# Routing stage on VectorE (row one-hots, share splitting) and the first row gathers of the expert stage

A Trainium2 kernel in raw Bass, reviewed for correctness before it was run.

## The reference

~~~python
import numpy as np
import jax
import jax.numpy as jnp
def _softmax(x, axis=-1):
    return jax.nn.softmax(x, axis=axis)
def _gelu(x):
    return jax.nn.gelu(x, approximate=True)
def _silu(x):
    return jax.nn.silu(x)
def _sigmoid(x):
    return jax.nn.sigmoid(x)
def _layernorm(x, axis=-1, eps=1e-05):
    m = jnp.mean(x, axis=axis, keepdims=True)
    v = jnp.var(x, axis=axis, keepdims=True)
    return (x - m) / jnp.sqrt(v + eps)
def _scatter_add(tgt, idx, src, axis=0):
    return tgt.at[idx].add(src)
def _segment_sum(src, seg, n):
    return jax.ops.segment_sum(src, seg, n)
kernel_name = 'mk_decoder_postln_d1_seqx_r4_b63617'
def setup_inputs(seed: int=0):
    np.random.seed(seed)
    _w = jnp.asarray
    def _rec_inputs():
        import jax
        import jax.numpy as jnp
        _rk = jax.random.key(seed)
        x = -0.0002928 + 1 * jax.random.normal(jax.random.fold_in(_rk, 1), (16, 128, 256), jnp.float32)
        _lenS = 128 - jax.random.randint(jax.random.fold_in(_rk, 7), (16,), 0, max(1, 128 // 4) + 1, jnp.int32)
        _lenS2 = 128 - jax.random.randint(jax.random.fold_in(_rk, 8), (16,), 0, max(1, 128 // 4) + 1, jnp.int32)
        _ctx_1024P = jax.random.normal(jax.random.fold_in(_rk, 11), (16, 16, 256), jnp.float32)
        _ctx_1024c = jax.random.dirichlet(jax.random.fold_in(_rk, 511), 0.3 * jnp.ones((16,), jnp.float32), (16, 128))
        _ctx_1024t = jnp.einsum('bsk,bkd->bsd', _ctx_1024c, _ctx_1024P)
        _ctx_1024t = _ctx_1024t * jax.lax.rsqrt(jnp.mean(jnp.square(_ctx_1024t)) + 1e-12) * 0.953939
        ctx_1024 = -1.39393e-06 + 0.999914 * (_ctx_1024t + 0.3 * jax.random.normal(jax.random.fold_in(_rk, 611), (16, 128, 256), jnp.float32))
        return (x, ctx_1024)
    x, ctx_1024 = _rec_inputs()
    def _L0_attn_setup():
        import jax, jax.numpy as jnp
        import numpy as np
        B, T, C = (4, 512, 256)
        def wkv(k, v, w, u, reverse):
            def step(carry, kv):
                num, den, mx = carry
                k_t, v_t = kv
                ku = k_t + u
                m = jnp.maximum(mx, ku)
                e1 = jnp.exp(mx - m)
                e2 = jnp.exp(ku - m)
                y = (e1 * num + e2 * v_t) / (e1 * den + e2)
                mw = mx + w
                mn = jnp.maximum(mw, k_t)
                e1s = jnp.exp(mw - mn)
                e2s = jnp.exp(k_t - mn)
                return ((e1s * num + e2s * v_t, e1s * den + e2s, mn), y)
            z = jnp.zeros_like(k[:, 0])
            init = (z, z, jnp.full_like(z, -1e+38))
            ks = jnp.swapaxes(k, 0, 1)
            vs = jnp.swapaxes(v, 0, 1)
            _, ys = jax.lax.scan(step, init, (ks, vs), reverse=reverse)
            return jnp.swapaxes(ys, 0, 1)
        key = jax.random.key(seed)
        k1, k2, k3, k4, k5, k6, k7 = jax.random.split(key, 7)
        x = jax.random.normal(k1, (B, T, C), dtype=jnp.float32)
        rkv_w = jax.random.normal(k2, (6 * C, C), dtype=jnp.float32) / np.sqrt(C)
        out_w = jax.random.normal(k3, (C, 2 * C), dtype=jnp.float32) / np.sqrt(2 * C)
        time_decay = jax.random.uniform(k4, (C,), jnp.float32, -6.0, -5.0)
        time_first = jax.random.uniform(k5, (C,), jnp.float32, -3.0, 0.0)
        time_decay_rev = jax.random.uniform(k6, (C,), jnp.float32, -6.0, -5.0)
        time_first_rev = jax.random.uniform(k7, (C,), jnp.float32, -3.0, 0.0)
        return {'x': x, 'rkv_w': rkv_w, 'out_w': out_w, 'time_decay': time_decay, 'time_first': time_first, 'time_decay_rev': time_decay_rev, 'time_first_rev': time_first_rev}
    _L0_attn_all = _L0_attn_setup()
    _L0_attn_in = {k: v for k, v in _L0_attn_all.items() if k in ('rkv_w', 'out_w', 'time_decay', 'time_first', 'time_decay_rev', 'time_first_rev')}
    del _L0_attn_all
    def _L0_xattn_setup():
        import jax, jax.numpy as jnp
        import numpy as np
        H = 16
        D_MODEL = 256
        D_K = D_MODEL // H
        def _split_heads(x, B, S):
            return x.reshape(B, S, H, D_K).transpose(0, 2, 1, 3)
        key = jax.random.key(seed)
        ks = jax.random.split(key, 11)
        B, S, D = (2, 512, D_MODEL)
        sc = 1.0 / np.sqrt(D)
        return {'query': jax.random.normal(ks[0], (B, S, D), jnp.float32), 'key': jax.random.normal(ks[1], (B, S, D), jnp.float32), 'value': jax.random.normal(ks[2], (B, S, D), jnp.float32), 'Wq': jax.random.normal(ks[3], (D, D), jnp.float32) * sc, 'bq': jnp.zeros((D,), jnp.float32), 'Wk': jax.random.normal(ks[4], (D, D), jnp.float32) * sc, 'bk': jnp.zeros((D,), jnp.float32), 'Wv': jax.random.normal(ks[5], (D, D), jnp.float32) * sc, 'bv': jnp.zeros((D,), jnp.float32), 'Wo': jax.random.normal(ks[6], (D, D), jnp.float32) * sc, 'bo': jnp.zeros((D,), jnp.float32)}
    _L0_xattn_all = _L0_xattn_setup()
    _L0_xattn_in = {k: v for k, v in _L0_xattn_all.items() if k in ('Wq', 'bq', 'Wk', 'bk', 'Wv', 'bv', 'Wo', 'bo')}
    del _L0_xattn_all
    def _L0_ffn_setup():
        import jax, jax.numpy as jnp
        import numpy as np
        H, KVH, HD, D = (8, 2, 128, 256)
        E, TOPK, FFN = (8, 2, 896)
        THETA, EPS = (1000000.0, 1e-05)
        NBITS, GS = (4, 128)
        QMAX = float(2 ** NBITS - 1)
        NEG = -1e+30
        def qgroup(w):
            shp = w.shape
            w2 = w.reshape(-1, GS)
            wmax = jnp.max(w2, -1, keepdims=True)
            wmin = jnp.min(w2, -1, keepdims=True)
            scales = jnp.clip(wmax - wmin, 1e-05, None) / QMAX
            base = jnp.clip(jnp.round(-wmin / scales), 0.0, QMAX)
            wq = (jnp.clip(jnp.round(w2 / scales) + base, 0.0, QMAX) - base) * scales
            return wq.reshape(shp)
        def rms(x, g):
            return x * jax.lax.rsqrt(jnp.mean(x * x, -1, keepdims=True) + EPS) * g
        def rot_half(x):
            h = x.shape[-1] // 2
            return jnp.concatenate([-x[..., h:], x[..., :h]], axis=-1)
        key = jax.random.key(seed)
        ks = jax.random.split(key, 12)
        B, S = (2, 256)
        n = lambda k, s: 0.02 * jax.random.normal(k, s, dtype=jnp.float32)
        return {'hidden_states': jax.random.normal(ks[0], (B, S, D), dtype=jnp.float32), 'w_q': n(ks[1], (H * HD, D)), 'w_k': n(ks[2], (KVH * HD, D)), 'w_v': n(ks[3], (KVH * HD, D)), 'w_o': n(ks[4], (D, H * HD)), 'g1': jnp.ones((D,), jnp.float32), 'g2': jnp.ones((D,), jnp.float32), 'w_gate': n(ks[5], (E, D)), 'w1': n(ks[6], (E, FFN, D)), 'w3': n(ks[7], (E, FFN, D)), 'w2': n(ks[8], (E, D, FFN))}
    _L0_ffn_all = _L0_ffn_setup()
    _L0_ffn_in = {k: v for k, v in _L0_ffn_all.items() if k in ('w_q', 'w_k', 'w_v', 'w_o', 'g1', 'g2', 'w_gate', 'w1', 'w3', 'w2')}
    del _L0_ffn_all
    return {'x': x, 'ctx_1024': ctx_1024, 'L0_attn_rkv_w': _L0_attn_in['rkv_w'], 'L0_attn_out_w': _L0_attn_in['out_w'], 'L0_attn_time_decay': _L0_attn_in['time_decay'], 'L0_attn_time_first': _L0_attn_in['time_first'], 'L0_attn_time_decay_rev': _L0_attn_in['time_decay_rev'], 'L0_attn_time_first_rev': _L0_attn_in['time_first_rev'], 'L0_xattn_Wq': _L0_xattn_in['Wq'], 'L0_xattn_bq': _L0_xattn_in['bq'], 'L0_xattn_Wk': _L0_xattn_in['Wk'], 'L0_xattn_bk': _L0_xattn_in['bk'], 'L0_xattn_Wv': _L0_xattn_in['Wv'], 'L0_xattn_bv': _L0_xattn_in['bv'], 'L0_xattn_Wo': _L0_xattn_in['Wo'], 'L0_xattn_bo': _L0_xattn_in['bo'], 'L0_ffn_w_q': _L0_ffn_in['w_q'], 'L0_ffn_w_k': _L0_ffn_in['w_k'], 'L0_ffn_w_v': _L0_ffn_in['w_v'], 'L0_ffn_w_o': _L0_ffn_in['w_o'], 'L0_ffn_g1': _L0_ffn_in['g1'], 'L0_ffn_g2': _L0_ffn_in['g2'], 'L0_ffn_w_gate': _L0_ffn_in['w_gate'], 'L0_ffn_w1': _L0_ffn_in['w1'], 'L0_ffn_w3': _L0_ffn_in['w3'], 'L0_ffn_w2': _L0_ffn_in['w2']}
def reference(x, ctx_1024, L0_attn_rkv_w, L0_attn_out_w, L0_attn_time_decay, L0_attn_time_first, L0_attn_time_decay_rev, L0_attn_time_first_rev, L0_xattn_Wq, L0_xattn_bq, L0_xattn_Wk, L0_xattn_bk, L0_xattn_Wv, L0_xattn_bv, L0_xattn_Wo, L0_xattn_bo, L0_ffn_w_q, L0_ffn_w_k, L0_ffn_w_v, L0_ffn_w_o, L0_ffn_g1, L0_ffn_g2, L0_ffn_w_gate, L0_ffn_w1, L0_ffn_w3, L0_ffn_w2):
    import jax
    import jax.numpy as jnp
    def _L0_attn_ref(x, rkv_w, out_w, time_decay, time_first, time_decay_rev, time_first_rev):
        import jax, jax.numpy as jnp
        import numpy as np
        B, T, C = (4, 512, 256)
        def wkv(k, v, w, u, reverse):
            def step(carry, kv):
                num, den, mx = carry
                k_t, v_t = kv
                ku = k_t + u
                m = jnp.maximum(mx, ku)
                e1 = jnp.exp(mx - m)
                e2 = jnp.exp(ku - m)
                y = (e1 * num + e2 * v_t) / (e1 * den + e2)
                mw = mx + w
                mn = jnp.maximum(mw, k_t)
                e1s = jnp.exp(mw - mn)
                e2s = jnp.exp(k_t - mn)
                return ((e1s * num + e2s * v_t, e1s * den + e2s, mn), y)
            z = jnp.zeros_like(k[:, 0])
            init = (z, z, jnp.full_like(z, -1e+38))
            ks = jnp.swapaxes(k, 0, 1)
            vs = jnp.swapaxes(v, 0, 1)
            _, ys = jax.lax.scan(step, init, (ks, vs), reverse=reverse)
            return jnp.swapaxes(ys, 0, 1)
        b, t, c = x.shape
        rkv = jnp.einsum('btc,dc->btd', x, rkv_w).reshape(b, t, 2, 3, c)
        r_f, k_f, v_f = (rkv[:, :, 0, 0], rkv[:, :, 0, 1], rkv[:, :, 0, 2])
        r_b, k_b, v_b = (rkv[:, :, 1, 0], rkv[:, :, 1, 1], rkv[:, :, 1, 2])
        out_f = jax.nn.sigmoid(r_f) * wkv(k_f, v_f, -jnp.exp(time_decay), time_first, False)
        out_b = jax.nn.sigmoid(r_b) * wkv(k_b, v_b, -jnp.exp(time_decay_rev), time_first_rev, True)
        out_cat = jnp.concatenate([out_f, out_b], axis=-1)
        return jnp.einsum('btd,cd->btc', out_cat, out_w)
    def _L0_xattn_ref(query, key, value, Wq, bq, Wk, bk, Wv, bv, Wo, bo):
        import jax, jax.numpy as jnp
        import numpy as np
        H = 16
        D_MODEL = 256
        D_K = D_MODEL // H
        def _split_heads(x, B, S):
            return x.reshape(B, S, H, D_K).transpose(0, 2, 1, 3)
        B, S, D = query.shape
        q = _split_heads(query @ Wq + bq, B, S)
        k = _split_heads(key @ Wk + bk, B, key.shape[1])
        v = _split_heads(value @ Wv + bv, B, value.shape[1])
        scores = jnp.einsum('bhqd,bhkd->bhqk', q, k) / jnp.sqrt(jnp.asarray(D_K, q.dtype))
        p_attn = jax.nn.softmax(scores, axis=-1)
        x = jnp.einsum('bhqk,bhkd->bhqd', p_attn, v)
        x = x.transpose(0, 2, 1, 3).reshape(B, S, H * D_K)
        return x @ Wo + bo
    def _L0_ffn_ref(hidden_states, w_q, w_k, w_v, w_o, g1, g2, w_gate, w1, w3, w2):
        import jax, jax.numpy as jnp
        import numpy as np
        H, KVH, HD, D = (8, 2, 128, 256)
        E, TOPK, FFN = (8, 2, 896)
        THETA, EPS = (1000000.0, 1e-05)
        NBITS, GS = (4, 128)
        QMAX = float(2 ** NBITS - 1)
        NEG = -1e+30
        def qgroup(w):
            shp = w.shape
            w2 = w.reshape(-1, GS)
            wmax = jnp.max(w2, -1, keepdims=True)
            wmin = jnp.min(w2, -1, keepdims=True)
            scales = jnp.clip(wmax - wmin, 1e-05, None) / QMAX
            base = jnp.clip(jnp.round(-wmin / scales), 0.0, QMAX)
            wq = (jnp.clip(jnp.round(w2 / scales) + base, 0.0, QMAX) - base) * scales
            return wq.reshape(shp)
        def rms(x, g):
            return x * jax.lax.rsqrt(jnp.mean(x * x, -1, keepdims=True) + EPS) * g
        def rot_half(x):
            h = x.shape[-1] // 2
            return jnp.concatenate([-x[..., h:], x[..., :h]], axis=-1)
        B, S, _ = hidden_states.shape
        T = B * S
        xn = rms(hidden_states, g1)
        q = (xn @ qgroup(w_q).T).reshape(B, S, H, HD).transpose(0, 2, 1, 3)
        k = (xn @ qgroup(w_k).T).reshape(B, S, KVH, HD).transpose(0, 2, 1, 3)
        v = (xn @ qgroup(w_v).T).reshape(B, S, KVH, HD).transpose(0, 2, 1, 3)
        k = qgroup(k)
        pos = jnp.arange(S, dtype=jnp.float32)
        inv = 1.0 / THETA ** (jnp.arange(0, HD, 2, dtype=jnp.float32) / HD)
        freqs = pos[:, None] * inv[None, :]
        emb = jnp.concatenate([freqs, freqs], axis=-1)
        cos = jnp.cos(emb)[None, None]
        sin = jnp.sin(emb)[None, None]
        q = q * cos + rot_half(q) * sin
        k = k * cos + rot_half(k) * sin
        rep = H // KVH
        k = jnp.repeat(k, rep, axis=1)
        v = jnp.repeat(v, rep, axis=1)
        v = qgroup(v)
        scores = jnp.einsum('bhqd,bhkd->bhqk', q, k) / np.float32(np.sqrt(HD))
        causal = jnp.tril(jnp.ones((S, S), dtype=bool))
        scores = jnp.where(causal[None, None], scores, NEG)
        attn = jax.nn.softmax(scores, axis=-1)
        o = jnp.einsum('bhqk,bhkd->bhqd', attn, v).transpose(0, 2, 1, 3).reshape(B, S, H * HD)
        h = hidden_states + o @ qgroup(w_o).T
        hn = rms(h, g2).reshape(T, D)
        logits = hn @ w_gate.T
        probs = jax.nn.softmax(logits, axis=-1)
        tv, ti = jax.lax.top_k(probs, TOPK)
        tv = tv / jnp.sum(tv, axis=-1, keepdims=True)
        rw = jnp.zeros((T, E), hn.dtype).at[jnp.arange(T)[:, None], ti].set(tv)
        moe = jnp.zeros((T, D), hn.dtype)
        for e in range(E):
            up = jax.nn.silu(hn @ qgroup(w1[e]).T) * (hn @ qgroup(w3[e]).T)
            moe = moe + rw[:, e:e + 1] * (up @ qgroup(w2[e]).T)
        return h + moe.reshape(B, S, D)
    x = _layernorm(x + _L0_attn_ref(x, L0_attn_rkv_w, L0_attn_out_w, L0_attn_time_decay, L0_attn_time_first, L0_attn_time_decay_rev, L0_attn_time_first_rev), axis=-1)
    x = _layernorm(x + _L0_xattn_ref(x, ctx_1024, ctx_1024, L0_xattn_Wq, L0_xattn_bq, L0_xattn_Wk, L0_xattn_bk, L0_xattn_Wv, L0_xattn_bv, L0_xattn_Wo, L0_xattn_bo), axis=-1)
    x = _layernorm(x + _L0_ffn_ref(x, L0_ffn_w_q, L0_ffn_w_k, L0_ffn_w_v, L0_ffn_w_o, L0_ffn_g1, L0_ffn_g2, L0_ffn_w_gate, L0_ffn_w1, L0_ffn_w3, L0_ffn_w2), axis=-1)
    return x
_drawn_inputs = setup_inputs
def setup_inputs(seed=0):
    import zlib
    import numpy as np
    out = dict(_drawn_inputs(seed))
    spreads = {'L0_xattn_bq': (0.0, 0.396),
     'L0_xattn_bk': (0.0, 0.8),
     'L0_xattn_bv': (0.0, 0.1),
     'L0_xattn_bo': (0.0, 0.1),
     'L0_ffn_g1': (1.0, 0.6),
     'L0_ffn_g2': (1.0, 0.6)}
    factors = {'L0_attn_time_decay': 8.0,
     'L0_attn_time_first': 6.195,
     'L0_attn_time_decay_rev': 8.0,
     'L0_attn_time_first_rev': 5.555,
     'L0_ffn_w_q': 8.0,
     'L0_ffn_w_k': 8.0,
     'L0_ffn_w_gate': 5.075,
     'L0_ffn_w1': 4.604,
     'L0_ffn_w3': 4.524,
     'L0_ffn_w2': 4.525}
    for name, (base, spread) in spreads.items():
        noise = np.random.default_rng([zlib.crc32(name.encode()), seed]).standard_normal(out[name].shape)
        drawn = base * np.exp(spread * noise) if base else spread * noise
        out[name] = jnp.asarray(drawn.astype(out[name].dtype))
    for name, factor in factors.items():
        out[name] = (out[name] * factor).astype(out[name].dtype)
    return out
~~~

## The kernel before

This version passed the check below.

Parts that the change does not touch are left out, as marked.

~~~python
from contextlib import ExitStack
import numpy as np
import concourse.bass as bass
from concourse import mybir
F32 = mybir.dt.float32
I32 = mybir.dt.int32
BF16 = mybir.dt.bfloat16
ALU = mybir.AluOpType
ACT = mybir.ActivationFunctionType
AX = mybir.AxisListType
P = 128
B, S, D = 16, 128, 256
TOK = B * S
DC = D // P
GROUPS, GB = 4, 4
GT = GB * S
UNITS = 4
XH, XK = 16, 16
HALF, QUAD = 8, 4
BAND = QUAD * XK
QH, KVH, HD = 8, 2, 128
REP = QH // KVH
E, FFN = 8, 896
FC = FFN // P
LEVELS = 15.0
TILES = 14
NUMBERS = 3 + E
LATE = 5
PREPARED = NUMBERS - LATE
WHOLES = 2 * E
ROWS = P
BLOCKS = (2 * TOK + E * (ROWS - 1)) // ROWS
JOB = TILES * P
BANKS_JOB = 4
MAGIC = 12582912.0
LOWEST = -1e38
MASKED = -1e30
EPS = 1e-5
C_ID, C_COS, C_SIN, C_MASK, C_BEFORE, C_ONES, C_HEAD = 0, 128, 256, 384, 512, 640, 768
C_IOTA, C_TOKEN, C_LANE = 776, 784, 800
C_PLACE, C_SPARE = 928, 960
C_END = 999
class Steps:
# ... lines 44 to 52 left out
    def done(self, turns, per):
        assert self.at == per, f"{self.at} steps a turn, not {per}"
        self.start += turns * per
        self.base, self.at = self.start, 0
def wide(ap, n):
    p, a = ap.shape
    return ap.rearrange("p (a o) -> p a o", o=1).to_broadcast([p, a, n])
def each(ap, n):
    p, w = ap.shape
    return ap.rearrange("p (o w) -> p o w", o=1).to_broadcast([p, n, w])
class Shared:
    def __init__(self, nc, t, out, top):
        self.nc, self.t, self.out, self.top = nc, t, out, top
        self.steps = {}
        def dram(name, shape, dt=F32):
            return nc.dram_tensor(name, shape, dt, kind="Internal").ap()
# ... lines 69 to 75 left out
        self.banks = top.enter_context(nc.psum_tensor("banks", [P, 8, 512], F32))
# ... lines 77 to 93 left out
        self.row_loaded = [self.semaphore(f"row_loaded{j}") for j in range(2)]
        self.res_loaded = [self.semaphore(f"res_loaded{j}") for j in range(2)]
        self.attend_loads = self.semaphore("attend_loads")
# ... lines 97 to 104 left out
        self.whole_in = [self.semaphore(f"whole_in{j}") for j in range(2)]
        self.cross_loads = self.semaphore("cross_loads")
        self.rows_in = [self.semaphore(f"rows_in{j}") for j in range(2)]
# ... lines 108 to 119 left out
        self.first_loads = self.semaphore("first_loads")
        self.mix_loads = self.semaphore("mix_loads")
        self.group_in = self.semaphore("group_in")
        self.begun = self.semaphore("begun")
        self.begins = {stage: n + 1 for n, stage in enumerate(("mix", "cross", "attend", "route"))}
        self.s_consts = self.semaphore("s_consts")
        self.s_fill = self.semaphore("s_fill")
        self.s_held = self.semaphore("s_held")
    def semaphore(self, name):
        return self.top.enter_context(self.nc.semaphore(name))
    def buffer(self, stack, name, shape, dt=F32):
        return stack.enter_context(self.nc.sbuf_tensor(name, [P] + shape, dt))
    def begin(self, sp, stage):
        sp.sem_inc(self.begun, 1)
    def load_mix_half(self, sp, src, dst, c, loads):
# ... lines 135 to 151 left out
    def load_cross_rows(self, sp, j, n):
        sp.dma_start(self.x_in[j][:, :], self.mixed_d[bass.ds(n * S, S), :]).then_inc(self.rows_in[j], 16)
        sp.dma_start(self.ctx_t[j][:, :, :], self.t["ctx_t"].rearrange("(c p) n -> p c n", p=P)[
            :, :, bass.ds(n * S, S)]).then_inc(self.rows_in[j], 16)
    def load_whole(self, sp, j, n):
        sp.dma_start(self.whole_raw[j][:, :, :], self.t["weight_jobs"][bass.ds(NUMBERS + n, 1)].rearrange(
            "o p (a b) -> (o p) a b", a=TILES)).then_inc(self.whole_in[j], 16)
    def load_attend_rows(self, sp, dst, sem, n):
        sp.dma_start(dst[:, :], self.crossed_d[bass.ds(n * S, S), :]).then_inc(sem, 16)
    def load_attend_weights(self, sp):
        t = self.t
# ... lines 163 to 168 left out
MAX, MIN, SCALE, INV, BASE, LOW, HIGH, TMP = range(8)
BIAS, NEG_MIN, SHIFT = LOW, MIN, HIGH
# ... lines 171 to 189 left out
def prep_stage(k):
# ... lines 191 to 197 left out
    k.raw_in = raw_in = [k.semaphore(f"raw_in{j}") for j in range(3)]
    stored = [k.semaphore(f"stored{j}") for j in range(3)]
    k.scale_ready = scale_ready = k.semaphore("scale_ready")
    k.rounded = rounded = k.semaphore("rounded")
    k.clipped = clipped = k.semaphore("clipped")
    k.tiles_turned = tiles_turned = k.semaphore("tiles_turned")
    k.bank_read = bank_read = k.semaphore("bank_read")
    k.dequantised = dequantised = k.semaphore("dequantised")
# ... lines 206 to 316 left out
def mix_stage(k):
# ... lines 318 to 320 left out
    LOADS, FIRST_LOADS = 5, 4
# ... lines 322 to 335 left out
    decay_ready = k.semaphore("decay_ready")
    rkv_ready = k.semaphore("rkv_ready")
    vr_ready = k.semaphore("vr_ready")
    gaps_ready = k.semaphore("gaps_ready")
    weights_ready = k.semaphore("weights_ready")
    new_ready = k.semaphore("new_ready")
    scans_ready = k.semaphore("scans_ready")
    sums_ready = k.semaphore("sums_ready")
    unit_done = k.semaphore("unit_done")
    unit_joined = k.semaphore("unit_joined")
    mix_var = k.semaphore("mix_var")
    mix_scale = k.semaphore("mix_scale")
    mix_normed = k.semaphore("mix_normed")
    mix_stored = k.semaphore("mix_stored")
    N = GROUPS * UNITS
    rows_out = banks[:, 6:8, :].rearrange("p m (b d) -> p (m b) d", b=2)
    FROM_PAST, FROM_NEW, OLD, NOW = range(4)
    EDGES, INNER = slice(0, 4, 3), slice(1, 3)
    def in_groups(emit, eng, st=None, per=None):
        for u in range(UNITS):
            emit(u, u, 0, True, False)
# ... lines 357 to 446 left out
    def scalar(act):
        st = k.steps["act"]
        def begin(u, n):
            take_gate(act, u, n)
            soften(u, n)
# ... lines 452 to 506 left out
    def vector(dve):
        st = k.steps["dve"]
        def gaps(u, n):
# ... lines 510 to 524 left out
            dve.scalar_tensor_tensor(out=now, in0=keys, scalar=first[:, u:u + 1], in1=before,
                                     op0=ALU.add, op1=ALU.subtract).then_inc(gaps_ready, 1)
        def scans(u, n):
            p = u % 2
# ... lines 529 to 545 left out
        def norm(g):
# ... lines 547 to 556 left out
            st.wait()
            dve.tensor_scalar(ln_eps[:, :], ln_mean[:, :, 1], EPS, None, ALU.add).then_inc(mix_var, 1)
        def norm_rows(g):
            dve.wait_ge(mix_scale, g + 1)
# ... lines 561 to 605 left out
def cross_stage(k):
# ... lines 607 to 632 left out
    scale_ready = k.semaphore("whole_scale_ready")
    rounded = k.semaphore("whole_rounded")
    clipped = k.semaphore("whole_clipped")
    whole_ready = k.semaphore("whole_ready")
    whole_turned = k.semaphore("whole_turned")
    whole_read = k.semaphore("whole_read")
    whole_stored = [k.semaphore(f"whole_stored{j}") for j in range(2)]
    steps_stored = [k.semaphore(f"whole_steps_stored{j}") for j in range(2)]
    assert WHOLES == B
    ROUNDS = 4
    ROUND_PARTS = (range(0, 2), range(2, 8), range(8, TILES))
    x_turned = k.semaphore("cross_x_turned")
    x_t_ready = k.semaphore("x_t_ready")
    qk_ready = k.semaphore("qk_ready")
    qk_read = k.semaphore("qk_read")
    v_ready = k.semaphore("v_ready")
    v_read = k.semaphore("v_read")
    spread_ready = k.semaphore("spread_ready")
    bias_added = k.semaphore("bias_added")
    scores_ready = k.semaphore("scores_ready")
    scores_read = k.semaphore("scores_read")
    exp_ready = k.semaphore("exp_ready")
    probs_turned = k.semaphore("probs_turned")
    probs_t_ready = k.semaphore("probs_t_ready")
    heads_summed = k.semaphore("heads_summed")
    heads_ready = k.semaphore("heads_ready")
    heads_turned = k.semaphore("heads_turned")
    heads_t_ready = k.semaphore("heads_t_ready")
    joined_ready = k.semaphore("joined_ready")
    cross_var = k.semaphore("cross_var")
    cross_scale = k.semaphore("cross_scale")
    cross_normed = k.semaphore("cross_normed")
    k.cross_stored = [k.semaphore(f"cross_stored{j}") for j in range(2)]
    LOADS = 7
    TURNS = B // 2
    TURN, QK, V, SCORES, PROBS_T, HEADS = 0, 1, 2, 3, 5, 7
    joined_read = k.semaphore("joined_read")
    def in_steps(emit, eng, st=None, per=None):
        emit(0, 0, -1, False, 2)
        if st:
# ... lines 673 to 682 left out
    def sync(sp):
        def store(j, n):
            sp.wait_ge(cross_normed, n + 1)
            sp.dma_start(k.crossed_d[bass.ds(n * S, S), :], crossed[j][:, :]).then_inc(k.cross_stored[j], 16)
        def store_steps(j, n):
            sp.wait_ge(scale_ready, n + 1)
            sp.dma_start(k.steps_d[bass.ds(n, 1)].rearrange("o p a -> (o p) a"), stat[j][:, SCALE, :]).then_inc(
                steps_stored[j], 16)
        def store_whole(j, n):
# ... lines 692 to 725 left out
    def tensor(pe):
# ... lines 727 to 729 left out
        pe.sem_inc(probs_turned, 4)
        def front(j, n, i, begin=False):
            pe.wait_ge(rows_in[j], 32 * i + 32)
            if not begin:
                pe.wait_ge(heads_t_ready, n)
# ... lines 735 to 754 left out
            last.then_inc(v_ready, 1)
        def scores(j, h, n, begin=False):
            pe.wait_ge(spread_ready, 2 * n + h + 1)
            if not begin:
# ... lines 759 to 921 left out
    def gpsimd(pool):
# ... lines 923 to 925 left out
        def spread_keys(j, h, n):
            pool.wait_ge(qk_read, n + 1)
            pool.wait_ge(scores_ready, 2 * n + h + 1)
            pool.tensor_tensor(spread[h][:, :, :], each(k_t[j][:, h, :], QUAD), wide(head_mask, S),
                               ALU.mult).then_inc(spread_ready, 1)
        def add_bias(j, n, i, begin=False):
            pool.wait_ge(rows_in[j], 32 * i + 32)
            if not begin:
                pool.wait_ge(joined_read, n)
# ... lines 935 to 962 left out
    def vector(dve):
# ... lines 964 to 968 left out
        def peaks(h, n):
# ... lines 970 to 973 left out
            dve.wait_ge(probs_turned, 4 * n + 2 * h + 2)
            dve.tensor_tensor(probs[h][:, :, :], chunk, wide(peak[h][:, :], S), ALU.subtract).then_inc(scores_read, 1)
        def normalise(j, n):
            dve.wait_ge(heads_summed, n + 1)
            all_heads = banks[:, HEADS, 0:XH * (XK + 1)].rearrange("p (h d) -> p h d", h=XH)
            st.did(dve.reciprocal(total[:, :], all_heads[:, :, XK]))
            st.wait()
            dve.tensor_tensor(heads[j][:, :, :], all_heads[:, :, 0:XK], wide(total[:, :], XK), ALU.mult).then_inc(
                heads_ready, 1)
        def join_stats(j, n):
# ... lines 984 to 988 left out
        def join_norm(j, n, i):
            dve.wait_ge(cross_scale, n + 1)
            dve.wait_ge(k.cross_stored[j], 16 * i + 16)
            dve.tensor_scalar(crossed[j][:, :], joined[j][:, :], ln[j][:, 6:7], ln[j][:, 9:10],
                              ALU.subtract, ALU.mult).then_inc(cross_normed, 1)
        def range_of(j, n, i):
            dve.wait_ge(raw_in[j], 16 * i + 16)
# ... lines 996 to 1044 left out
def attend_stage(k):
    nc, t, banks = k.nc, k.t, k.banks
    weights, gate_w, gains = k.attend_w, k.gate_w, k.gains
    QKV = (QH + 2 * KVH) * HD
# ... lines 1049 to 1053 left out
    k.expert_loads = k.semaphore("expert_loads")
    k.steps_loaded = k.semaphore("steps_loaded")
    late_peaked = k.semaphore("late_peaked")
# ... lines 1057 to 1086 left out
    s = {n: k.semaphore(n) for n in names}
    k.logits_read = k.semaphore("logits_read")
    row_in, row_res, row_loaded, res_loaded = k.row_in, k.row_res, k.row_loaded, k.res_loaded
    attend_stored = [k.semaphore(f"attend_stored{j}") for j in range(2)]
    k.summed_in = summed_in = [k.semaphore(f"summed_in{j}") for j in range(2)]
    LOADS, TURNS = 6, B // 2
    TURN, Q, KV, PROBS_T, Q_T = 0, 1, 3, 4, 6
    HALF_HD = HD // 2
# ... lines 1095 to 1097 left out
    HALF = (range(0, 8), range(8, TILES))
    PARTS = ((range(0, 4), range(4, 7)), (range(7, 11), range(11, TILES)))
# ... lines 1100 to 1105 left out
    def sync(sp):
# ... lines 1107 to 1114 left out
        def element(j, n, i, rows=True, res=True):
# ... lines 1116 to 1119 left out
            sp.wait_ge(s["parts_ready"], n + 3)
            sp.dma_start(k.normed_d[bass.ds(n * S, S), :], parts[j][:, :, :].rearrange("p a d -> p (a d)")).then_inc(
                attend_stored[j], 16)
            sp.wait_ge(s["residual_ready"], n + 1)
            sp.dma_start(k.summed_d[bass.ds(n * S, S), :], residual[j][:, :]).then_inc(summed_in[j], 16)
            if res:
                k.load_attend_rows(sp, row_res[j], res_loaded[j], n + 2)
# ... lines 1127 to 1132 left out
        sp.wait_ge(k.s_consts, 16)
        sp.dma_start(k.summed_d[TOK:TOK + ROWS, :], k.consts[:, 0:D]).then_inc(summed_in[0], 16)
        sp.sem_inc(summed_in[1], 16)
        load_late(0)
# ... lines 1137 to 1147 left out
    X_FIRST, Q_FIRST = 1, (1, 4)
# ... lines 1149 to 1158 left out
    def tensor(pe):
# ... lines 1160 to 1162 left out
        def turn_x(n, at=Q_T):
# ... lines 1164 to 1166 left out
            last.then_inc(s["xn_turned"], 1)
        def project_kv(n, begin=False):
            pe.wait_ge(s["xn_t_ready"], n + 1)
            if not begin:
# ... lines 1171 to 1277 left out
    def scalar(act):
# ... lines 1279 to 1315 left out
        def take_logits(n):
            act.wait_ge(s["logits_ready"], n + 1)
            act.copy(k.logits[:, bass.ds(n, 1), :], banks[:, TURN:TURN + 1, D:D + E]).then_inc(k.logits_read, 1)
        def round_late(q, part):
            if part == 0:
# ... lines 1321 to 1368 left out
    def gpsimd(pool):
# ... lines 1370 to 1383 left out
        def split(j, n, i):
# ... lines 1385 to 1392 left out
            st.wait()
            pool.tensor_tensor(parts[j][:, 2, :], rest[:, :], parts[j][:, 1, :], ALU.subtract).then_inc(s["parts_ready"], 1)
        def shift_late(q):
            pool.wait_ge(k.clipped, job(q) + 1)
            st.did(pool.tensor_tensor(late(q), late(q), wide(late_stat[q % 3][:, BIAS, :], P), ALU.subtract))
        def scale_late(q):
            st.wait()
            pool.tensor_tensor(late(q), late(q), wide(late_stat[q % 3][:, SCALE, :], P), ALU.mult).then_inc(k.dequantised, 1)
        def step(j, n, i, prev, more):
            if 4 <= n < 4 + 2 * LATE:
# ... lines 1403 to 1408 left out
            pool.wait_ge(s["share_ready"], n + 1)
            pool.tensor_tensor(probs[:, :, :], probs[:, :, :], wide(share[:, :], S), ALU.mult).then_inc(s["probs_ready"], 1)
            if more:
                for m in range(2):
# ... lines 1413 to 1433 left out
    def vector(dve):
# ... lines 1435 to 1504 left out
        def mask_scores(n):
# ... lines 1506 to 1508 left out
            dve.scalar_tensor_tensor(out=probs[:, :, :], in0=banks[:, Q:Q + 2, :].rearrange("p m (a d) -> p (m a) d", a=4),
                                     scalar=float(HD) ** -0.5, in1=each(mask, QH), op0=ALU.mult, op1=ALU.add).then_inc(s["masked"], 1)
            dve.wait_ge(s["masked"], n + 1)
            dve.tensor_reduce(low_peak[:, :], probs[:, :, :], AX.X, ALU.max, negate=True).then_inc(s["peaked"], 1)
        def shares(n):
            dve.wait_ge(s["exped"], n + 1)
            dve.reciprocal(share[:, :], total[:, :]).then_inc(s["share_ready"], 1)
# ... lines 1516 to 1576 left out
def route_stage(k):
# ... lines 1578 to 1586 left out
    norm = k.buffer(k.top, "route_norm", [2, B])
    row_hit = k.buffer(k.top, "row_hit", [2, B, ROWS], BF16)
    block_hit = k.buffer(k.top, "block_hit", [2, B, BLOCKS], BF16)
    share_part = k.buffer(k.top, "share_part", [3, 2, B], BF16)
    with ExitStack() as own:
        counts = k.buffer(own, "counts", [E, B])
# ... lines 1593 to 1597 left out
        sums = k.buffer(own, "place_sums", [2, B])
        lane = k.buffer(own, "lane", [2, B])
        block_of = k.buffer(own, "block_of", [2, B])
        place_hit = k.buffer(own, "place_hit", [2, B, 2, BLOCKS], BF16)
        share_rest = k.buffer(own, "share_rest", [2, 2, B])
        token = k.buffer(own, "route_token", [BLOCKS])
        lane_of = k.buffer(own, "lane_of", [BLOCKS])
        spare = k.buffer(own, "spare", [BLOCKS])
# ... lines 1606 to 1608 left out
    second_ready = k.semaphore("second_ready")
    second_exped = k.semaphore("second_exped")
    chosen_ready = k.semaphore("chosen_ready")
    counted = k.semaphore("counted")
    blocks_hit = k.semaphore("blocks_hit")
    lanes_hit = k.semaphore("lanes_hit")
    hits_ready = k.semaphore("hits_ready")
    tokens_summed = k.semaphore("tokens_summed")
    k.blocks_ready = k.semaphore("blocks_ready")
    k.tokens_ready = k.semaphore("tokens_ready")
    k.shares_split = k.semaphore("shares_split")
    k.row_hit, k.block_hit, k.share_part = row_hit, block_hit, share_part
    NEED, BLOCKS_E, UPTO_E, BEGIN, TOTAL, SHIFT = range(6)
    OF_PLACE = banks[:, 1, 0:2 * BLOCKS]
    TILE_OF, LANE_OF = (banks[:, 1, a * BLOCKS:(a + 1) * BLOCKS] for a in range(2))
    RANK, ALL = banks[:, 0, 0:B * E], banks[:, 0, B * E:2 * B * E]
    def sync(sp):
        k.begin(sp, "route")
    def tensor(pe):
        pe.wait_ge(chosen_ready, 1)
# ... lines 1629 to 1631 left out
        for m in range(2):
            pe.wait_ge(hits_ready, m + 1)
            pe.wait_ge(lanes_hit, m + 1)
            for b in range(B):
                last = pe.matmul(OF_PLACE, row_hit[:, m, b, :], place_hit[:, m, b, :, :].rearrange("p a b -> p (a b)"),
                                 start=(m == 0 and b == 0), stop=(m == 1 and b == B - 1))
        last.then_inc(tokens_summed, 1)
# ... lines 1639 to 1648 left out
    def vector(dve):
        st = k.steps["dve"]
        iota = each(k.consts[:, C_IOTA:C_IOTA + E], B)
        def step(ins):
            st.did(ins)
            st.wait()
        def choose(m, logits):
            step(dve.tensor_reduce(peak[:, m, :], logits, AX.X, ALU.max))
            step(dve.tensor_tensor(key[:, :, :], logits, wide(peak[:, m, :], E), ALU.is_lt))
            step(dve.scalar_tensor_tensor(out=key[:, :, :], in0=key[:, :, :], scalar=float(E), in1=iota,
                                          op0=ALU.mult, op1=ALU.add))
            step(dve.tensor_reduce(index[:, m, :], key[:, :, :], AX.X, ALU.min))
            step(dve.tensor_tensor(chosen[m][:, :, :], iota, wide(index[:, m, :], E), ALU.is_equal))
        dve.wait_ge(k.steps_loaded, 16)
        step(dve.reciprocal(k.step_pairs[:, :, 0, :], k.level_steps[:, :, :, 0]))
# ... lines 1664 to 1666 left out
        step(dve.tensor_reduce(norm[:, 0, :], k.logits[:, :, :], AX.X, ALU.max))
        step(dve.tensor_tensor(less[:, :, :], k.logits[:, :, :], wide(norm[:, 0, :], E), ALU.subtract))
        choose(0, less[:, :, :])
        step(dve.scalar_tensor_tensor(out=other[:, :, :], in0=chosen[0][:, :, :], scalar=LOWEST, in1=less[:, :, :],
# ... lines 1671 to 1674 left out
        dve.wait_ge(second_exped, 1)
        step(dve.tensor_scalar(norm[:, 1, :], second[:, :], 1.0, None, ALU.add))
        step(dve.reciprocal(k.shares[:, 0, :], norm[:, 1, :]))
        step(dve.tensor_tensor(k.shares[:, 1, :], k.shares[:, 0, :], second[:, :], ALU.mult))
        dve.wait_ge(k.begun, k.begins["route"])
        dve.wait_ge(counted, 1)
        step(dve.tensor_copy(counts[:, :, :], ALL.rearrange("p (b e) -> p e b", b=B)))
        ones = k.consts[:, C_ONES:C_ONES + P]
        step(dve.tensor_tensor_scan(upto[:, :, :].rearrange("p e b -> p (e b)"), ones,
                                    counts[:, :, :].rearrange("p e b -> p (e b)"), 0.0, ALU.mult, ALU.add))
        step(dve.tensor_tensor(before[:, :, :], upto[:, :, :], counts[:, :, :], ALU.subtract))
        a = per_expert
        step(dve.tensor_tensor(a[:, TOTAL, :], upto[:, :, B - 1], before[:, :, 0], ALU.subtract))
        step(dve.tensor_scalar(a[:, NEED, :], a[:, TOTAL, :], 1.0 / ROWS, 0.5 - 0.5 / ROWS, ALU.mult, ALU.add))
        step(dve.tensor_scalar(a[:, BLOCKS_E, :], a[:, NEED, :], MAGIC, MAGIC, ALU.add, ALU.subtract))
        step(dve.tensor_tensor_scan(a[:, UPTO_E, :], ones[:, 0:E], a[:, BLOCKS_E, :], 0.0, ALU.mult, ALU.add))
        step(dve.tensor_tensor(a[:, BEGIN, :], a[:, UPTO_E, :], a[:, BLOCKS_E, :], ALU.subtract))
        step(dve.scalar_tensor_tensor(out=a[:, SHIFT, :], in0=a[:, BEGIN, :], scalar=float(ROWS), in1=before[:, :, 0],
                                      op0=ALU.mult, op1=ALU.subtract))
        step(dve.tensor_tensor(place[:, :, :], RANK.rearrange("p (b e) -> p b e", b=B), each(a[:, SHIFT, :], B), ALU.add))
        step(dve.tensor_tensor(place[:, :, :], place[:, :, :], before[:, :, :].rearrange("p e b -> p b e"), ALU.add))
        for m in range(2):
            step(dve.tensor_tensor(hit[m][:, :, :], place[:, :, :], chosen[m][:, :, :], ALU.mult))
            step(dve.tensor_reduce(sums[:, m, :], hit[m][:, :, :], AX.X, ALU.add))
        step(dve.tensor_scalar(lane[:, :, :], sums[:, :, :], 1.0 / ROWS, 0.5 / ROWS - 0.5, ALU.mult, ALU.add))
        step(dve.tensor_scalar(block_of[:, :, :], lane[:, :, :], MAGIC, MAGIC, ALU.add, ALU.subtract))
        step(dve.scalar_tensor_tensor(out=lane[:, :, :], in0=block_of[:, :, :], scalar=-float(ROWS), in1=sums[:, :, :],
                                      op0=ALU.mult, op1=ALU.add))
        lanes, blocks = k.consts[:, C_LANE:C_LANE + ROWS], k.consts[:, C_LANE:C_LANE + BLOCKS]
        for m in range(2):
            dve.tensor_tensor(block_hit[:, m, :, :], wide(block_of[:, m, :], BLOCKS), each(blocks, B),
                              ALU.is_equal).then_inc(blocks_hit, 1)
            dve.tensor_tensor(row_hit[:, m, :, :], wide(lane[:, m, :], ROWS), each(lanes, B), ALU.is_equal)
            dve.wait_ge(blocks_hit, m + 1)
            dve.tensor_tensor(place_hit[:, m, :, 0, :], block_hit[:, m, :, :], wide(k.consts[:, C_PLACE:C_PLACE + B], BLOCKS),
                              ALU.mult).then_inc(hits_ready, 1)
        all_shares = k.shares[:, :, :]
        step(dve.tensor_copy(share_part[:, 0, :, :], all_shares))
        step(dve.tensor_tensor(share_rest[:, 0, :, :], all_shares, share_part[:, 0, :, :], ALU.subtract))
        step(dve.tensor_copy(share_part[:, 1, :, :], share_rest[:, 0, :, :]))
        step(dve.tensor_tensor(share_rest[:, 1, :, :], share_rest[:, 0, :, :], share_part[:, 1, :, :], ALU.subtract))
        dve.tensor_copy(share_part[:, 2, :, :], share_rest[:, 1, :, :]).then_inc(k.shares_split, 1)
        step(dve.tensor_tensor(passed[:, :, :], wide(blocks, E), each(a[:, UPTO_E, :], BLOCKS), ALU.is_ge))
        step(dve.tensor_reduce(block_sum[:, 0, :], passed[:, :, :], AX.X, ALU.add))
        step(dve.tensor_scalar(block_sum[:, 1, :], block_sum[:, 0, :], float(E - 1), None, ALU.min))
        dve.tensor_copy(k.block_expert[:, :], block_sum[:, 1, :]).then_inc(k.blocks_ready, 1)
        dve.wait_ge(tokens_summed, 1)
        step(dve.tensor_copy(lane_of[:, :], LANE_OF))
        dve.scalar_tensor_tensor(out=k.token_of[:, :], in0=TILE_OF, scalar=float(P), in1=lane_of[:, :],
                                 op0=ALU.mult, op1=ALU.add).then_inc(k.tokens_ready, 1)
        st.did(dve.scalar_tensor_tensor(out=spare[:, :], in0=TILE_OF, scalar=1.0, in1=k.consts[:, C_SPARE:C_SPARE + BLOCKS],
                                        op0=ALU.is_lt, op1=ALU.mult))
        step(dve.scalar_tensor_tensor(out=token[:, :], in0=TILE_OF, scalar=float(P), in1=lane_of[:, :], op0=ALU.mult, op1=ALU.add))
        dve.tensor_tensor(k.target_of[:, :], spare[:, :], token[:, :], ALU.add).then_inc(k.tokens_ready, 1)
        st.done(1, st.at)
    return sync, tensor, vector, scalar, gpsimd
def experts_stage(k):
    nc, t, banks = k.nc, k.t, k.banks
    with ExitStack() as own:
        target = [k.buffer(own, f"expert_target{j}", [1], I32) for j in range(2)]
        share = [k.buffer(own, f"expert_share{j}", [1]) for j in range(2)]
        token = [k.buffer(own, f"token{j}", [1], I32) for j in range(2)]
        steps = [k.buffer(own, f"expert_steps{j}", [2, 2, FC]) for j in range(2)]
        rows = [k.buffer(own, f"expert_rows{j}", [3 * DC, P], BF16) for j in range(2)]
        parts = [k.buffer(own, f"expert_parts{j}", [3, DC, ROWS], BF16) for j in range(2)]
        chunk = [k.buffer(own, f"expert_chunk{a}", [2, ROWS]) for a in range(2)]
        gate = [k.buffer(own, f"expert_gate{a}", [2, ROWS]) for a in range(2)]
        silu = [k.buffer(own, f"silu{a}", [ROWS]) for a in range(2)]
        up = [k.buffer(own, f"up{j}", [FC, ROWS]) for j in range(2)]
        y = [k.buffer(own, f"expert_y{j}", [D]) for j in range(2)]
        share_hit = k.buffer(own, "share_hit", [2, B, 3, BLOCKS], BF16)
        share_sum = k.buffer(own, "share_sum", [3, BLOCKS])
    shares_hit = k.semaphore("shares_hit")
    shares_summed = k.semaphore("shares_summed")
    shares_ready = k.semaphore("shares_ready")
    rows_in = [k.semaphore(f"expert_rows_in{j}") for j in range(2)]
    steps_ready = k.semaphore("expert_steps_ready")
    target_ready = k.semaphore("target_ready")
    k.scattered = scattered = [k.semaphore(f"scattered{j}") for j in range(2)]
    block_turned = k.semaphore("block_turned")
    parts_ready = k.semaphore("expert_parts_ready")
    up_summed = k.semaphore("up_summed")
    chunk_ready = k.semaphore("chunk_ready")
    gate_ready = k.semaphore("gate_ready")
    silu_ready = k.semaphore("silu_ready")
    up_ready = k.semaphore("up_ready")
    y_summed = k.semaphore("y_summed")
    y_ready = k.semaphore("y_ready")
    UP, TURN, Y = 0, 4, 6
    OF_SHARE = banks[:, Y + 1, 0:3 * BLOCKS]
    TURNS = BLOCKS // 2
    assert BLOCKS % 2
    AHEAD = 4
    def in_steps(emit, eng, st=None, per=None):
        emit(0, 0, 0, False, 2)
        for j in (1, 0):
# ... lines 1771 to 1782 left out
    def bank(j, f):
        g = FC * (1 - j) + f
        return UP + g % 4, 2 if g < 2 else 4
    def slot(j, f):
        return (FC * (1 - j) + f) % 2
# ... lines 1788 to 1793 left out
    def tensor(pe):
        def turn(j, n, i):
            pe.wait_ge(rows_in[j], 16 * i + 16)
            for a in range(3 * DC):
                last = pe.transpose(turned(j)[:, a * P:(a + 1) * P], rows[j][:, a, :], k.ident16[:, :])
            last.then_inc(block_turned, 1)
        def expert_of(n):
            return pe.value_load(k.block_expert[0:1, bass.ds(n, 1)], min_val=0, max_val=E - 1)
        def up_product(j, n, f, expert):
            at, before = bank(j, f)
            pe.wait_ge(gate_ready, FC * n + f + 1 + AHEAD - before)
            for m in range(2):
                for c in range(DC):
                    for a in range(3):
                        last = pe.matmul(
                            banks[:, at, (m * DC + c) * ROWS:(m * DC + c + 1) * ROWS],
                            levels[:, bass.ds(expert * (2 * JOB) + (m * JOB + (f * DC + c) * P), P)],
                            parts[j][:, a, c, :], start=(a == 0), stop=(a == 2))
            last.then_inc(up_summed, 1)
        def down_product(j, n, f, expert):
            if f == 0:
                pe.wait_ge(y_ready, n + 1)
            pe.wait_ge(up_ready, FC * n + f + 1)
            last = pe.matmul(banks[:, Y + j, 0:D], up[j][:, f, :], down[:, bass.ds(expert * JOB + f * D, D)],
                             start=(f == 0), stop=(f == FC - 1))
            if f == FC - 1:
                last.then_inc(y_summed, 1)
        def step(j, n, i, prev, more):
            expert = expert_of(n)
            last_expert = expert_of(n - 1) if prev else None
            pe.wait_ge(parts_ready, n + 1)
            for f in range(FC):
# ... lines 1826 to 1828 left out
                if more and f == 2:
                    turn(1 - j, n + 1, i + 1 if prev else 0)
            if not prev:
                sum_shares()
        def sum_shares():
            for m in range(2):
                pe.wait_ge(shares_hit, m + 1)
                for b in range(B):
                    last = pe.matmul(OF_SHARE, k.row_hit[:, m, b, :], share_hit[:, m, b, :, :].rearrange("p a b -> p (a b)"),
                                     start=(m == 0 and b == 0), stop=(m == 1 and b == B - 1))
            last.then_inc(shares_summed, 1)
# ... lines 1840 to 1896 left out
                                     in1=silu[slot(j, f)][:, :], op0=ALU.mult, op1=ALU.mult).then_inc(up_ready, 1)
        def step(j, n, i, prev, more):
            dve.wait_ge(steps_ready, n + 1)
            for f in range(FC):
                second_chunk(j, n, f)
                if f:
                    multiply(j, n, f - 1)
            multiply(j, n, FC - 1)
            if not prev:
                join_shares()
        def join_shares():
            st = k.steps["dve"]
            dve.wait_ge(shares_summed, 1)
            st.did(dve.tensor_copy(share_sum[:, :, :], OF_SHARE.rearrange("p (a b) -> p a b", a=3)))
            st.wait()
            st.did(dve.tensor_tensor(share_sum[:, 0, :], share_sum[:, 0, :], share_sum[:, 1, :], ALU.add))
            st.wait()
            dve.tensor_tensor(k.share_of[:, :], share_sum[:, 0, :], share_sum[:, 2, :], ALU.add).then_inc(shares_ready, 1)
            st.done(1, 2)
        dve.sem_inc(gate_ready, AHEAD)
        in_steps(step, dve)
    def gpsimd(pool):
        st = k.steps["pool"]
        def gather(j, n, begin=False):
            if not begin:
                pool.wait_ge(block_turned, n - 1)
            st.did(pool.tensor_copy(token[j][:, :], k.token_of[:, bass.ds(n, 1)]))
            st.wait()
            pool.sem_inc(k.s_held, 1)
            pool.indirect_dma_start(out=rows[j][:, :, :].rearrange("p a s -> p (a s)"), out_offset=None, in_=k.normed_d,
                                    in_offset=bass.IndirectOffsetOnAxis(ap=token[j][:, :], axis=0)).then_inc(rows_in[j], 16)
        def take_steps(j, n, begin=False):
            expert = pool.value_load(k.block_expert[0:1, bass.ds(n, 1)], min_val=0, max_val=E - 1)
            if not begin:
                pool.wait_ge(up_ready, FC * (n - 1))
            pool.tensor_copy(steps[j][:, :, :, :].rearrange("p m a f -> p m (a f)"),
                             step_pairs[:, bass.ds(2 * expert, 2), :]).then_inc(steps_ready, 1)
        def aim(j, n, i):
            if not (isinstance(i, int) and i == 0):
                pool.wait_ge(scattered[j], 16 * i)
            pool.wait_ge(y_ready, n + 1)
            if isinstance(n, int) and n == 0:
                pool.wait_ge(shares_ready, 1)
            pool.tensor_copy(target[j][:, :], k.target_of[:, bass.ds(n, 1)])
            pool.tensor_copy(share[j][:, :], k.share_of[:, bass.ds(n, 1)]).then_inc(target_ready, 1)
        def scatter(j, n, i):
            pool.wait_ge(y_ready, n + 3)
            pool.wait_ge(target_ready, n + 1)
            if j == 1 or not (isinstance(i, int) and i == 0):
                pool.wait_ge(scattered[1 - j], 16 * i + 16 * j)
            pool.sem_inc(k.s_held, 1)
            pool.indirect_dma_start(out=k.summed_d, out_offset=bass.IndirectOffsetOnAxis(ap=target[j][:, :], axis=0),
                                    in_=y[j][:, :], in_offset=None, compute_op=ALU.add).then_inc(scattered[j], 16)
        def step(j, n, i, prev, more):
            if more:
# ... lines 1952 to 1966 left out
        take_steps(0, 0, True)
        pool.wait_ge(k.shares_split, 1)
        for m in range(2):
            for a in range(3):
                last = pool.tensor_tensor(share_hit[:, m, :, a, :], k.block_hit[:, m, :, :], wide(k.share_part[:, a, m, :], BLOCKS),
                                          ALU.mult)
            last.then_inc(shares_hit, 1)
# ... lines 1974 to 1976 left out
def finish_stage(k):
    nc, t = k.nc, k.t
    GROUP = 2
    N_GROUPS = B // GROUP
# ... lines 1981 to 1988 left out
    LOADS = 4
    sums_in = k.row_loaded + k.res_loaded
    ROWS_IN = 16 * (B // 2)
    finish_var = k.semaphore("finish_var")
    finish_scale = k.semaphore("finish_scale")
    finish_normed = k.semaphore("finish_normed")
    finish_stored = k.semaphore("finish_stored")
    def tiles(g):
        return slice(GROUP * g, GROUP * (g + 1))
    def dram_rows(of, at):
        return of[at.start * P:at.stop * P, :].rearrange("(b p) n -> p b n", p=P)
    def sync(sp):
        for j in range(2):
# ... lines 2002 to 2009 left out
    def vector(dve):
        st = k.steps["dve"]
        for g in range(N_GROUPS):
# ... lines 2013 to 2020 left out
            st.wait()
            dve.tensor_scalar(eps[:, tiles(g)], mean[:, tiles(g), 1], EPS, None, ALU.add).then_inc(finish_var, 1)
            dve.tensor_scalar(minus_mean[:, tiles(g)], mean[:, tiles(g), 0], -1.0, None, ALU.mult).then_inc(finish_var, 1)
        st.done(1, st.at)
    def gpsimd(pool):
# ... lines 2026 to 2040 left out
STAGES = (prep_stage, mix_stage, cross_stage, attend_stage, route_stage, experts_stage, finish_stage)
def decoder_layer(nc, t, out):
    with ExitStack() as top:
        k = Shared(nc, t, out, top)
        stages = [stage(k) for stage in STAGES]
        steps = {eng: k.semaphore(f"{eng}_steps") for eng in ("dve", "act", "pool")}
# ... lines 2047 to 2081 left out
def shape_constants():
# ... lines 2083 to 2085 left out
    inv = np.float32(1.0) / np.float32(1000000.0) ** (np.arange(0, HD, 2, dtype=np.float32) / np.float32(HD))
    angle = (i.astype(np.float32)[:, None] * inv[None, :]).astype(np.float32)
    angle = np.concatenate([angle, angle], axis=1)
    c[:, C_COS:C_COS + HD] = np.cos(angle)
# ... lines 2090 to 2133 left out
def build(nc, arrays):
    t = {n.removeprefix("in_"): nc.dram_tensor(n, a.shape, F32, kind="ExternalInput").ap() for n, a in arrays.items()}
    out = nc.dram_tensor("decoded", (TOK, D), F32, kind="ExternalOutput").ap()
# ... lines 2137 to 2146 left out
~~~

## The change

The change shortens the path from the routing decision to the first expert block. The row one-hots are built with one `tensor_scalar` per token tile, using the lane as a per-partition scalar, instead of one doubly broadcast `tensor_tensor`. The three-way bf16 split of the shares moves behind the token and target tables, because the shares are needed later than the tokens. The first two gathers take their row indices straight from `k.token_of`, with no copy into `token[j]`.

~~~diff
--- before.py
+++ after.py
@@ -1703,18 +1703,13 @@
         lanes, blocks = k.consts[:, C_LANE:C_LANE + ROWS], k.consts[:, C_LANE:C_LANE + BLOCKS]
         for m in range(2):
             dve.tensor_tensor(block_hit[:, m, :, :], wide(block_of[:, m, :], BLOCKS), each(blocks, B),
                               ALU.is_equal).then_inc(blocks_hit, 1)
-            dve.tensor_tensor(row_hit[:, m, :, :], wide(lane[:, m, :], ROWS), each(lanes, B), ALU.is_equal)
+            for b in range(B):
+                dve.tensor_scalar(row_hit[:, m, b, :], lanes, lane[:, m, b:b + 1], None, ALU.is_equal)
             dve.wait_ge(blocks_hit, m + 1)
             dve.tensor_tensor(place_hit[:, m, :, 0, :], block_hit[:, m, :, :], wide(k.consts[:, C_PLACE:C_PLACE + B], BLOCKS),
                               ALU.mult).then_inc(hits_ready, 1)
-        all_shares = k.shares[:, :, :]
-        step(dve.tensor_copy(share_part[:, 0, :, :], all_shares))
-        step(dve.tensor_tensor(share_rest[:, 0, :, :], all_shares, share_part[:, 0, :, :], ALU.subtract))
-        step(dve.tensor_copy(share_part[:, 1, :, :], share_rest[:, 0, :, :]))
-        step(dve.tensor_tensor(share_rest[:, 1, :, :], share_rest[:, 0, :, :], share_part[:, 1, :, :], ALU.subtract))
-        dve.tensor_copy(share_part[:, 2, :, :], share_rest[:, 1, :, :]).then_inc(k.shares_split, 1)
         step(dve.tensor_tensor(passed[:, :, :], wide(blocks, E), each(a[:, UPTO_E, :], BLOCKS), ALU.is_ge))
         step(dve.tensor_reduce(block_sum[:, 0, :], passed[:, :, :], AX.X, ALU.add))
         step(dve.tensor_scalar(block_sum[:, 1, :], block_sum[:, 0, :], float(E - 1), None, ALU.min))
         dve.tensor_copy(k.block_expert[:, :], block_sum[:, 1, :]).then_inc(k.blocks_ready, 1)
@@ -1725,8 +1720,14 @@
         st.did(dve.scalar_tensor_tensor(out=spare[:, :], in0=TILE_OF, scalar=1.0, in1=k.consts[:, C_SPARE:C_SPARE + BLOCKS],
                                         op0=ALU.is_lt, op1=ALU.mult))
         step(dve.scalar_tensor_tensor(out=token[:, :], in0=TILE_OF, scalar=float(P), in1=lane_of[:, :], op0=ALU.mult, op1=ALU.add))
         dve.tensor_tensor(k.target_of[:, :], spare[:, :], token[:, :], ALU.add).then_inc(k.tokens_ready, 1)
+        all_shares = k.shares[:, :, :]
+        step(dve.tensor_copy(share_part[:, 0, :, :], all_shares))
+        step(dve.tensor_tensor(share_rest[:, 0, :, :], all_shares, share_part[:, 0, :, :], ALU.subtract))
+        step(dve.tensor_copy(share_part[:, 1, :, :], share_rest[:, 0, :, :]))
+        step(dve.tensor_tensor(share_rest[:, 1, :, :], share_rest[:, 0, :, :], share_part[:, 1, :, :], ALU.subtract))
+        dve.tensor_copy(share_part[:, 2, :, :], share_rest[:, 1, :, :]).then_inc(k.shares_split, 1)
         st.done(1, st.at)
     return sync, tensor, vector, scalar, gpsimd
 def experts_stage(k):
     nc, t, banks = k.nc, k.t, k.banks
@@ -1917,15 +1918,18 @@
         in_steps(step, dve)
     def gpsimd(pool):
         st = k.steps["pool"]
         def gather(j, n, begin=False):
-            if not begin:
+            of = token[j][:, :]
+            if begin:
+                of = k.token_of[:, n:n + 1]
+            else:
                 pool.wait_ge(block_turned, n - 1)
-            st.did(pool.tensor_copy(token[j][:, :], k.token_of[:, bass.ds(n, 1)]))
-            st.wait()
-            pool.sem_inc(k.s_held, 1)
+                st.did(pool.tensor_copy(of, k.token_of[:, bass.ds(n, 1)]))
+                st.wait()
+                pool.sem_inc(k.s_held, 1)
             pool.indirect_dma_start(out=rows[j][:, :, :].rearrange("p a s -> p (a s)"), out_offset=None, in_=k.normed_d,
-                                    in_offset=bass.IndirectOffsetOnAxis(ap=token[j][:, :], axis=0)).then_inc(rows_in[j], 16)
+                                    in_offset=bass.IndirectOffsetOnAxis(ap=of, axis=0)).then_inc(rows_in[j], 16)
         def take_steps(j, n, begin=False):
             expert = pool.value_load(k.block_expert[0:1, bass.ds(n, 1)], min_val=0, max_val=E - 1)
             if not begin:
                 pool.wait_ge(up_ready, FC * (n - 1))
~~~

## The check

The check is the build for the chip, then a run in the instruction-level simulator with its race detector on. The run must end, and the outputs must be finite and agree with the reference within bounds. The ways it can end:

A. it passes
B. a data race: two accesses to the same memory (SBUF, PSUM or DRAM) that nothing orders, a PSUM bank conflict among them
C. a semaphore race: a wait that different increments can meet, or an increment or clear that is not ordered with a wait and can change what the wait sees
D. deadlock or hang: instructions wait on each other for ever, whether the build finds the cycle, the simulator stops, or the run times out
E. NaN or inf turns up in an output or on the way
F. wrong values: finite, but they differ from the reference by more than the check allows
G. a read of memory that was never written or still holds another tile's data, or an access out of bounds
H. the build refuses the kernel: no space, an operand or instruction that the hardware rules do not allow, or a check of the builder such as low-precision accumulation
I. the chip stops the program with an error

## The review, before the run

**Row one-hots.** `row_hit[:, m, b, :]` compares `lanes` with `lane[:, m, b:b+1]`, the same fp32 values as before with the same meaning of b and l. The scalar is a [P, 1] fp32 operand, a form already used in `join_norm`. `lane` was produced under `step`, so its write has been waited for.

None of the 16 writes increments a semaphore. PE waits `hits_ready` ≥ m+1, which comes from the later `place_hit` instruction on the same in-order engine. The old single write relied on the same cover. `lanes_hit` has no producer in the shown vector code, and the change does not touch it.

**Share split, ordering.** Outside the split itself, `share_part` is read only by Pool after `pool.wait_ge(k.shares_split, 1)`, and the increment still sits on the last copy. `block_hit` is older than that increment. The DVE route code waits on `tokens_summed`, which needs only `hits_ready` and `lanes_hit`, so moving the split closes no cycle. The number of `step` calls is unchanged and `st.done(1, st.at)` still follows.

**Share split, memory.** `share_rest` lives in route's `own` stack, which closes before the expert buffers are allocated. `begins` has no entry for the expert stage, so only data flow protects the reuse. `share_rest` is now alive after `tokens_ready`, when gathers may already be landing.

The offsets assume six hidden buffers: `upto`, `before`, `per_expert`, `place` and two `hit`.
- Before `place_hit`: 3·512 + 192 + 512 + 1024 + 3·128 = 3648 bytes.
- `place_hit`, with BLOCKS = 39: 2·16·2·39·2 = 4992 bytes.
- `share_rest` therefore occupies about 8640 to 8896.

On the expert side, with 32-byte padding, `rows` covers 448–3520, `parts` ends at 6592, `chunk` at 8640, and `gate[0]` starts at 8640. Packed tightly, `gate[0]` starts at 8440. The early writes (`steps`, `rows`, `parts`) miss `share_rest`.

`gate` appears to be DVE's own output in `second_chunk`, so it follows the split in program order. PE's first up product also needs `gate_ready` ≥ 1, which comes from `dve.sem_inc(gate_ready, AHEAD)` after the whole route program. Coarser padding could move `chunk` onto `share_rest`, but even then PE stands behind that increment.

**PSUM.** `TILE_OF` and `LANE_OF` in bank 1 are read before the moved ops. The first expert use of banks 0–3 stands behind the same `sem_inc`. The moved ops touch no PSUM.

**First gathers.** `k.token_of[:, n:n+1]` is a static [P, 1] column. Its dtype is not shown and must be I32, since the removed copy could have been a conversion. The separate fp32 `token`, recomputed from the same expression to form `target_of`, suggests strongly that `token_of` is already integer. It is never rewritten, so an in-flight DMA cannot see its indices change. Its write increments `tokens_ready`, which Pool must already have waited for to make the old copy. `rows_in` counts are unchanged, and the first write of `token[j]` is now the gather of block 2+j.

**Counts.** Two `did` calls leave Pool's prologue. `Steps.done` asserts `self.at == per`, so a hidden literal count such as `st.done(1, 2)` there would stop the build; `st.at` would not. `s_held` has no visible waiter, so two fewer increments are harmless. In the first two gathers no `sem_inc` now stands between the last wait and the indirect DMA, where every other indirect DMA has one.

**Least trust:** `gather` with `begin=True`, for the step count, the missing `s_held` increment and the dtype. The lifetime of `share_rest` comes second.

Numerics are unchanged: same split, same comparisons.

A 74%, B 8%, C 2%, D 2%, E 1%, F 2%, G 2%, H 8%, I 1%

Forecast: A

## The result

The version failed with a data race.

~~~text
RaceCondition: Single-core race (core 0)
WRITE(expert_gate0) without proper synchronization with prior op READ(share_rest) which is DVE instruction #1332, but this WRITE is only synchronized with DVE instructions through #1331.
Prior Instruction I-7297 : DVE TensorCopy wait:S[dve_steps]>=552 out=[dt.bfloat16@share_part_set+64:[[96, 128], [1, 32]]] in=[dt.float32@share_rest_set+32:[[64, 128], [1, 32]]]  update:S[shares_split]++1
Current Instruction I-7304 : DVE TensorScalarPtr wait:S[chunk_ready]>=2 out=[dt.float32@expert_gate0_set:[[256, 128], [1, 128]]] in=[dt.float32@banks_set+128:[[4096, 128], [1, 128]], dt.float32@expert_steps0_set+8:[[28, 128], [1, 1]], dt.float32@expert_chunk0_set:[[256, 128], [1, 128]]] op0=AluOpType.mult reverse0=False op1=AluOpType.add reverse1=False apply_transpose=False is_tensor_scalar_addr=False is_scalar_tensor_tensor=True is_tensor_tensor_scan=False negate_second_output=False 
~~~

## The repair

A later version passed the same check. Against the failing version:

~~~diff
--- before.py
+++ after.py
@@ -1582,30 +1582,30 @@
     chosen = [k.buffer(k.top, f"chosen{m}", [B, E]) for m in range(2)]
     both = k.buffer(k.top, "both", [B, E])
     peak = k.buffer(k.top, "route_peak", [2, B])
     index = k.buffer(k.top, "index", [2, B])
     second = k.buffer(k.top, "second", [B])
     norm = k.buffer(k.top, "route_norm", [2, B])
     row_hit = k.buffer(k.top, "row_hit", [2, B, ROWS], BF16)
     block_hit = k.buffer(k.top, "block_hit", [2, B, BLOCKS], BF16)
     share_part = k.buffer(k.top, "share_part", [3, 2, B], BF16)
+    share_rest = k.buffer(k.top, "share_rest", [2, 2, B])
     with ExitStack() as own:
         counts = k.buffer(own, "counts", [E, B])
         upto = k.buffer(own, "upto", [E, B])
         before = k.buffer(own, "before", [E, B])
         per_expert = k.buffer(own, "per_expert", [6, E])
         place = k.buffer(own, "place", [B, E])
         hit = [k.buffer(own, f"hit{m}", [B, E]) for m in range(2)]
         sums = k.buffer(own, "place_sums", [2, B])
         lane = k.buffer(own, "lane", [2, B])
         block_of = k.buffer(own, "block_of", [2, B])
         place_hit = k.buffer(own, "place_hit", [2, B, 2, BLOCKS], BF16)
-        share_rest = k.buffer(own, "share_rest", [2, 2, B])
         token = k.buffer(own, "route_token", [BLOCKS])
         lane_of = k.buffer(own, "lane_of", [BLOCKS])
         spare = k.buffer(own, "spare", [BLOCKS])
         passed = k.buffer(own, "passed", [BLOCKS, E])
         block_sum = k.buffer(own, "block_sum", [2, BLOCKS])
         softened = k.buffer(own, "route_softened", [1])
     second_ready = k.semaphore("second_ready")
     second_exped = k.semaphore("second_exped")
     chosen_ready = k.semaphore("chosen_ready")
~~~

## Which parts matter

Each of these was run through the same check:

- only the part of the repair at lines 1591 to 1591 (from `with ExitStack() as own:`) of the failing version: was refused by the build ("ValueError: Tensor name 'share_rest' already used (TensorDebugInfo(tensor_name='share_rest', format='NHCW', shape=VecI64([128, 2, 2, 16]))) /   line 2142, in build: decoder_layer(nc, t, out) /   line 2050, in decoder_layer: stages = [stage(k) for stage in STAGES]")

## Why

**The fault.** `share_rest` is allocated with `k.buffer(own, "share_rest", [2, 2, B])`. The `own` stack closes when the route stage has been set up, so its bytes are handed out again to the expert buffers. The tool names `expert_gate0` as the buffer that writes over bytes read as `share_rest`.

The change moves the share split to the end of the route stage's VectorE program. Its last instruction is now `dve.tensor_copy(share_part[:, 2, :, :], share_rest[:, 1, :, :]).then_inc(k.shares_split, 1)`. That copy reads 32 fp32 values at element 32 of `share_rest`, and it is DVE instruction #1332.

**Why nothing orders the two.**
- The copy waits for `dve_steps` ≥ 552, the wait left by the `step` just before it, so it covers instructions before the copy and not the copy itself.
- Its own completion is signalled only on `shares_split`. The only visible wait on that is Pool's `pool.wait_ge(k.shares_split, 1)`.
- After it in the route program come only `st.done(1, st.at)`, which is Python bookkeeping in the lines shown, and the return.
- `dve.sem_inc(gate_ready, AHEAD)` follows in the expert stage but is not attached to the copy.
- The expert write to `expert_gate0` then waits for `chunk_ready` ≥ 2. By the message, the write is synchronised with DVE instructions only through #1331, one short of the copy.

Both instructions are on VectorE, and the detector gives no credit for program order alone.

**Why the old order passed.** The same copy stood before `step(dve.tensor_tensor(passed[:, :, :], ...))`. Each `step` waits on the engine's counter for an instruction issued after the copy. Those waits covered the copy's read long before the expert stage began. Moving the block to the end removed every later `step`. That the operands and increments are unchanged did not help.

**The repair.** It allocates `share_rest` from `k.top` and deletes the line under `own`. The buffer then outlives the stage, so no expert buffer shares its bytes and the conflicting pair no longer exists. No wait is added. This cures the reuse rather than hiding it, because a read and a write of different SBUF bytes need no order.

The two lines are one edit. The insertion alone was refused by the build, since the name `share_rest` was then declared twice. The deletion alone was not run.

The per-tile `row_hit` writes and the direct `k.token_of` gathers have nothing to do with the fault. The repair leaves both in place, and the check passes.

Another repair would keep the allocation and have VectorE wait for the copy after issuing it, for example with `dve.wait_ge(k.shares_split, 1)` (not run).

**Not settled.** The producers of `chunk_ready` are in lines left out, so what that wait proves is not visible; the copy's own wait on `dve_steps`, on the same engine, can account for the knowledge up to #1331. That #1331 is the second subtraction, into `share_rest[:, 1, :, :]`, fits the order of the code and the wait on `dve_steps`, but the message does not name it.

## On a chip

No harm on the chip is shown, and harm looks unlikely: the Trainium skill's page "VectorE: DVE Perf Modes" measures stale data for same-engine reads after writes with no semaphore, whereas here a later write follows an earlier 32-element read on the same queue, which "TensorE: Matmul & The Clock Gate" calls strict FIFO. The later write also has to wait for `chunk_ready` ≥ 2. Neither page promises this order, so the objection shown is the checker's.

## The review in hindsight

The review came close. It saw that `share_rest` lives in `own`, that its life now runs longer, and from assumed buffers it computed that `gate[0]` starts on the same bytes. It then closed the case with "`gate` appears to be DVE's own output in `second_chunk`, so it follows the split in program order." That took issue order on one engine as synchronisation.

The code shown speaks against this. Route wraps most of its VectorE statements in `step`, which records the instruction and waits, and `mask_scores` waits on `masked`, which VectorE itself has just incremented. The moved final copy has no such wait after it, while in its old place `step(dve.tensor_tensor(passed...` followed.

The supporting step, that PE stands behind `dve.sem_inc(gate_ready, AHEAD)`, has the same gap. That increment is not attached to the copy, and the Trainium skill's page "PSUM — Partial Sum Buffer" says a sequencer-side increment does not show that earlier engine work has completed. The place named least trustworthy, `gather` with `begin=True`, was sound: the repaired version keeps it and passes.

## What to carry to other kernels

When a block moves to the end of a stage, look at its last instruction and find which later wait on the same engine covers its reads as well as its writes. A wait that used to come after it may have been the only thing that released a scratch buffer whose bytes the next stage reuses. Do not accept program order on one engine as the order between an old read and a new write of shared bytes. Check that the writer waits on something that shows each earlier reader of those bytes complete, or that no later buffer can be given the bytes.
